# A change to a kernel

A Trainium2 kernel in Tile for eight cores. Each change is traced through the code before it is run; then its result is given, and at the end why.

## The inputs

The reference program's inputs, by name, type and shape, before any split over the cores:

~~~text
x: bfloat16 [16, 128, 96, 96]
L0_conv_ln1_w: bfloat16 [128]
L0_conv_ln1_b: bfloat16 [128]
L0_conv_wq: bfloat16 [128, 128]
L0_conv_wk: bfloat16 [128, 128]
L0_conv_wv: bfloat16 [128, 128]
L0_conv_wp: bfloat16 [128, 128]
L0_conv_ln2_w: bfloat16 [128]
L0_conv_ln2_b: bfloat16 [128]
L0_conv_w_in: bfloat16 [512, 128, 1, 1]
L0_conv_w_dw: bfloat16 [512, 1, 3, 3]
L0_conv_w_out: bfloat16 [128, 512, 1, 1]
~~~

## The kernel

This version passes the check below.

~~~python
import concourse.bass as bass
import concourse.tile as tile
from concourse import mybir
from concourse.libnrt import PhysicalAddress, logical_to_physical_core_id
from concourse.kernels.custom_comms.operand import get_peer_info
F32 = mybir.dt.float32
BF = mybir.dt.bfloat16
H16 = mybir.dt.float16
I32 = mybir.dt.int32
ALU = mybir.AluOpType
ACTF = mybir.ActivationFunctionType
ENG = mybir.EngineType
AX = mybir.AxisListType
C, H, W = 128, 96, 96
NT = H * W
IMGS = 2
NCH = 6
CR = H // NCH
CT = CR * W
HT = 384
TT = CT // 128
NB = 4
VW = 100
EPS = 1e-5
P = "L0_conv_"
def input_shard_spec():
    return {"x": (("core_a", "core_b", "hbm"), None, None, None)}
def kernel(tc, ins, outs):
    nc = tc.nc
    x, out = ins["x"], outs[0]
    V, S, G, PE, SP = nc.vector, nc.scalar, nc.gpsimd, nc.tensor, nc.sync
    NK = IMGS * NCH
    chunks = [(i, k) for i in range(IMGS) for k in range(NCH)]
    recv = nc.dram_tensor("recv", [NK, 7, 128, CT], BF)
    import contextlib
    with contextlib.ExitStack() as ctx:
        const = ctx.enter_context(tc.tile_pool(name="const", bufs=1))
        work = ctx.enter_context(tc.tile_pool(name="work", bufs=2))
        psum = ctx.enter_context(tc.tile_pool(name="psum", bufs=2, space=bass.MemoryType.PSUM))
        turn = [0]
        def pair(dt=F32):
            w = 512 if dt == F32 else 1024
            turn[0] += 1
            return psum.tile([128, 2, w], dt, name="pair", tag=f"pair{turn[0] % 3}", bufs=1)
        def one(dt=F32):
            w = 512 if dt == F32 else 1024
            return psum.tile([128, w], dt, name="one", tag="one", bufs=1)
        xs = [const.tile([128, NT], BF, name=f"x{i}") for i in range(IMGS)]
        def load_x(n):
            i, k = chunks[n]
            xi = x[i].rearrange("c h w -> c (h w)")
            SP.dma_start(out=xs[i][:, k * CT:(k + 1) * CT], in_=xi[:, k * CT:(k + 1) * CT])
        wqkv = const.tile([128, 4, 128], BF, name="wqkv")
        w_in = work.tile([128, NB, 128], BF, name="w_in", tag="fe", bufs=1)
        w_dw = const.tile([128, NB, 3, 3], BF, name="w_dw")
        w_out = work.tile([128, 512], BF, name="w_out", tag="X", bufs=1)
        lnp_b = const.tile([128, 4], BF, name="lnp_b")
        load_x(0)
        load_x(1)
        SP.dma_start(out=w_in[:], in_=ins[P + "w_in"].rearrange("(b o) i p q -> o b (i p q)", b=NB))
        SP.dma_start(out=w_dw[:], in_=ins[P + "w_dw"].rearrange("(b o) i y z -> o b (i y) z", b=NB))
        load_x(2)
        for n, key in enumerate(("ln1_w", "ln1_b", "ln2_w", "ln2_b")):
            SP.dma_start(out=lnp_b[:, n:n + 1], in_=ins[P + key].rearrange("(c o) -> c o", o=1))
        load_x(3)
        for n, key in enumerate(("wq", "wk", "wv", "wp")):
            SP.dma_start(out=wqkv[:, n, :], in_=ins[P + key][:, :])
        load_x(4)
        SP.dma_start(out=w_out[:], in_=ins[P + "w_out"].rearrange("o i p q -> o (i p q)"))
        for n in range(5, NK):
            load_x(n)
        ident = const.tile([128, 128], BF, name="ident")
        identf = const.tile([128, 128], F32, name="identf")
        identh = const.tile([128, 128], H16, name="identh")
        G.memset(identf[:], 0.0)
        G.affine_select(out=identf[:], in_=identf[:], compare_op=ALU.not_equal, fill=1.0, base=0,
                        pattern=[[-1, 128]], channel_multiplier=1)
        cmat = const.tile([128, 128], BF, name="cmat")
        V.tensor_scalar(out=cmat[:], in0=identf[:], scalar1=-1.0 / 128, scalar2=None, op0=ALU.add)
        V.tensor_copy(out=ident[:], in_=identf[:])
        V.tensor_copy(out=identh[:], in_=identf[:])
        onesd = const.tile([128, 1], BF, name="onesd")
        V.memset(onesd[:], 1.0 / 128)
        onesf = const.tile([128, 1], F32, name="onesf")
        V.memset(onesf[:], 1.0)
        nhalf = const.tile([128, TT], F32, name="nhalf")
        G.memset(nhalf[:], -0.5)
        mask = const.tile([128, 8, 16], F32, name="mask")
        G.memset(mask[:], 0.0)
        G.affine_select(out=mask[:], in_=mask[:], compare_op=ALU.is_ge, fill=-1e30, base=0,
                        pattern=[[-16, 8], [0, 16]], channel_multiplier=1)
        G.affine_select(out=mask[:], in_=mask[:], compare_op=ALU.is_ge, fill=-1e30, base=15,
                        pattern=[[16, 8], [0, 16]], channel_multiplier=-1)
        lnp = const.tile([128, 4], F32, name="lnp")
        ln1w, ln1b, ln2w, ln2b = (lnp[:, n:n + 1] for n in range(4))
        st_ = {}
        def ln_center(key, src, p):
            if p == 0:
                st_[key] = [work.tile([128, CT], BF, name="xc", bufs=3)]
            xc = st_[key][0]
            ps = pair()
            for h in range(2):
                o = (2 * p + h) * HT
                PE.matmul(ps[:, h, 0:HT], lhsT=cmat[:], rhs=src[:, o:o + HT], start=True, stop=True)
            S.copy(xc[:, 2 * p * HT:2 * (p + 1) * HT].rearrange("c (h t) -> c h t", h=2), ps[:, :, 0:HT])
        def ln_square(key, first):
            xc = st_[key][0]
            sq = work.tile([128, CT], BF, name="sq", bufs=2)
            if first:
                V.tensor_tensor(out=sq[:], in0=xc[:], in1=xc[:], op=ALU.mult)
            else:
                S.activation(sq[:], xc[:], ACTF.Square)
            st_[key].append(sq)
        def ln_rstd(key, first):
            xc, sq = st_[key]
            vp = one()
            for j in range(TT):
                PE.matmul(vp[:, j:j + 1], lhsT=sq[:, j * 128:(j + 1) * 128], rhs=onesd[:], start=True, stop=True)
            ve = work.tile([128, TT], F32, name="ve", bufs=3)
            V.tensor_scalar(out=ve[:], in0=vp[:, 0:TT], scalar1=EPS, scalar2=None, op0=ALU.add)
            r = work.tile([128, TT], F32, name="r", bufs=3)
            if first:
                S.activation(r[:], ve[:], ACTF.Sqrt)
                V.reciprocal(ve[:], r[:])
                r = ve
            else:
                G.tensor_tensor(out=r[:], in0=ve[:], in1=nhalf[:], op=ALU.pow)
            R = work.tile([128, TT, 128], BF, name="R", bufs=2)
            G.tensor_copy(out=R[:], in_=r[:].unsqueeze(2).to_broadcast([128, TT, 128]))
            st_[key] = [xc, R]
        def ln_apply(key, dst, p):
            xc, R = st_.pop(key) if p else st_[key]
            ps = pair()
            for h in range(2):
                for t in range(3):
                    PE.matmul(ps[:, h, t * 128:(t + 1) * 128], lhsT=R[:, (2 * p + h) * 3 + t, :],
                              rhs=ident[:], start=True, stop=True)
            sl = slice(2 * p * HT, 2 * (p + 1) * HT)
            V.tensor_tensor(out=dst[:, sl].rearrange("c (h t) -> c h t", h=2),
                            in0=xc[:, sl].rearrange("c (h t) -> c h t", h=2),
                            in1=ps[:, :, 0:HT], op=ALU.mult)
        zb = [const.tile([128, H + 2, W], BF, name=f"z{i}") for i in range(IMGS)]
        for i in range(IMGS):
            G.memset(zb[i][:, 0, :], 0.0)
            G.memset(zb[i][:, H + 1, :], 0.0)
        def zrows(i, k):
            return zb[i][:, 1 + k * CR:1 + (k + 1) * CR, :].rearrange("c h w -> c (h w)")
        def xcols(i, k):
            return xs[i][:, k * CT:(k + 1) * CT]
        XW = 132
        gps, xTs = {}, {}
        def p1_a(n):
            for p in range(2):
                ln_center(n, xcols(*chunks[n]), p)
        def p1_sq(n):
            ln_square(n, True)
        def p1_b(n):
            ln_rstd(n, True)
        def p1_c0(n):
            ln_apply(n, zrows(*chunks[n]), 0)
        def p1_c1(n):
            ln_apply(n, zrows(*chunks[n]), 1)
        def p1_d(n):
            zz = zrows(*chunks[n])
            ps = pair(BF)
            for j in range(TT):
                PE.transpose(ps[:, j // 6, (j % 6) * 128:(j % 6 + 1) * 128], zz[:, j * 128:(j + 1) * 128], ident[:])
            xT = xTs[n] = work.tile([128, TT, XW], BF, name="xT", tag="Sm", bufs=3)
            V.memset(xT[:, :, 128:129], 1.0)
            S.copy(xT[:, :, 0:128].rearrange("p (a b) c -> p a b c", a=2),
                   ps[:, :, 0:768].rearrange("p a (b c) -> p a b c", c=128))
        def p1_e(n):
            i, k = chunks[n]
            xT = xTs.pop(n)
            if k == 0:
                gps[i] = psum.tile([128, 512], F32, name="gram", tag="gram", bufs=1)
            for j in range(TT):
                PE.matmul(gps[i][:, 0:129], lhsT=xT[:, j, 0:128], rhs=xT[:, j, 0:129],
                          start=k == 0 and j == 0, stop=k == NCH - 1 and j == TT - 1)
        aw = {}
        def attn_weights():
            V.tensor_copy(out=lnp[:], in_=lnp_b[:])
            tp = pair(BF)
            for n in range(4):
                PE.transpose(tp[:, 0, n * 128:(n + 1) * 128], wqkv[:, n, :], ident[:])
            wT = work.tile([128, 2, 128], F32, name="wqkT", tag="pr", bufs=1)
            V.tensor_copy(out=wT[:], in_=tp[:, 0, 0:256].rearrange("p (a b) -> p a b", a=2))
            wpT = const.tile([128, 128], F32, name="wpT")
            V.tensor_copy(out=wpT[:], in_=tp[:, 0, 384:512])
            wvf = const.tile([128, 128], F32, name="wvf")
            V.tensor_copy(out=wvf[:], in_=wqkv[:, 2, :])
            aT = const.tile([128, 256], F32, name="aT")
            V.tensor_scalar(out=aT[:], in0=wT[:].rearrange("p a b -> p (a b)"), scalar1=ln1w, scalar2=None, op0=ALU.mult)
            bp = one()
            PE.matmul(bp[0:1, 0:256], lhsT=ln1b, rhs=wT[:].rearrange("p a b -> p (a b)"), start=True, stop=True)
            brow = const.tile([1, 256], F32, name="brow")
            V.tensor_copy(out=brow[:], in_=bp[0:1, 0:256])
            aw.update(wpT=wpT, wvf=wvf, aT=aT, brow=brow)
        mts = {}
        def attention(i):
            aT, brow, wpT, wvf = (aw[n] for n in ("aT", "brow", "wpT", "wvf"))
            gs = work.tile([128, 129], F32, name="gs", bufs=1)
            V.tensor_copy(out=gs[:], in_=gps[i][:, 0:129])
            ps = one()
            PE.matmul(ps[0:1, 0:128], lhsT=gs[:, 128:129], rhs=identf[:], start=True, stop=True)
            srow = work.tile([1, 128], F32, name="srow", bufs=1)
            V.tensor_copy(out=srow[:], in_=ps[0:1, 0:128])
            yield
            ps = one()
            PE.matmul(ps[:, 0:256], lhsT=gs[:, 0:128], rhs=aT[:], start=True, stop=False)
            PE.matmul(ps[:, 0:256], lhsT=srow[:], rhs=brow[:], start=False, stop=True)
            qk = work.tile([128, 256], F32, name="qk", bufs=1)
            V.tensor_copy(out=qk[:], in_=ps[:, 0:256])
            yield
            ps = one()
            PE.matmul(ps[0:1, 0:256], lhsT=gs[:, 128:129], rhs=aT[:], start=True, stop=True)
            qk0 = work.tile([1, 256], F32, name="qk0", bufs=1)
            V.scalar_tensor_tensor(out=qk0[:], in0=brow[:], scalar=float(NT), in1=ps[0:1, 0:256], op0=ALU.mult, op1=ALU.add)
            pr = work.tile([128, 256], F32, name="pr", tag="pr", bufs=1)
            V.tensor_tensor(out=pr[:], in0=qk[:], in1=aT[:], op=ALU.mult)
            pr0 = work.tile([1, 256], F32, name="pr0", bufs=1)
            V.tensor_tensor(out=pr0[:], in0=qk0[:], in1=brow[:], op=ALU.mult)
            yield
            ps = one()
            for n in range(2):
                PE.matmul(ps[:, n:n + 1], lhsT=pr[:, n * 128:(n + 1) * 128], rhs=onesf[:], start=True, stop=False)
                PE.matmul(ps[:, n:n + 1], lhsT=pr0[:, n * 128:(n + 1) * 128], rhs=onesf[0:1, :], start=False, stop=True)
            n2 = work.tile([128, 2], F32, name="n2", bufs=1)
            V.tensor_scalar(out=n2[:], in0=ps[:, 0:2], scalar1=1e-24, scalar2=None, op0=ALU.max)
            rn = work.tile([128, 2], F32, name="rn", bufs=1)
            G.tensor_tensor(out=rn[:], in0=n2[:], in1=nhalf[:, 0:2], op=ALU.pow)
            rq = work.tile([128, 1], F32, name="rq", bufs=1)
            V.tensor_scalar(out=rq[:], in0=rn[:, 0:1], scalar1=0.25, scalar2=None, op0=ALU.mult)
            yield
            ps = one()
            PE.matmul(ps[:, 0:128], lhsT=qk[:, 128:256], rhs=aT[:, 0:128], start=True, stop=False)
            PE.matmul(ps[:, 0:128], lhsT=qk0[:, 128:256], rhs=brow[:, 0:128], start=False, stop=True)
            st = work.tile([128, 128], F32, name="st", tag="st", bufs=1)
            V.tensor_scalar(out=st[:], in0=ps[:, 0:128], scalar1=rn[:, 1:2], scalar2=None, op0=ALU.mult)
            yield
            ps = one()
            PE.matmul(ps[:, 0:128], lhsT=st[:], rhs=identf[:], start=True, stop=True)
            lg = work.tile([128, 128], F32, name="lg", tag="lg", bufs=1)
            V.scalar_tensor_tensor(out=lg[:], in0=ps[:, 0:128], scalar=rq[:], in1=mask[:].rearrange("p a b -> p (a b)"),
                                   op0=ALU.mult, op1=ALU.add)
            mx = work.tile([128, 1], F32, name="mx", bufs=1)
            V.tensor_reduce(out=mx[:], in_=lg[:], axis=AX.X, op=ALU.max, negate=True)
            ex = work.tile([128, 128], F32, name="ex", bufs=1)
            sm = work.tile([128, 1], F32, name="sm", bufs=1)
            S.activation(ex[:], lg[:], ACTF.Exp, bias=mx[:], accum_out=sm[:])
            rs = work.tile([128, 1], F32, name="rs", bufs=1)
            V.reciprocal(rs[:], sm[:])
            at = work.tile([128, 128], F32, name="at", tag="lg", bufs=1)
            V.tensor_scalar(out=at[:], in0=ex[:], scalar1=rs[:], scalar2=None, op0=ALU.mult)
            yield
            ps = one()
            PE.matmul(ps[:, 0:128], lhsT=at[:], rhs=wpT[:], start=True, stop=True)
            t1 = work.tile([128, 128], F32, name="t1", tag="st", bufs=1)
            V.tensor_copy(out=t1[:], in_=ps[:, 0:128])
            yield
            ps = one()
            PE.matmul(ps[:, 0:128], lhsT=wvf[:], rhs=t1[:], start=True, stop=True)
            mf = work.tile([128, 128], F32, name="mf", bufs=1)
            V.tensor_copy(out=mf[:], in_=ps[:, 0:128])
            mt = const.tile([128, 128], BF, name=f"mt{i}")
            V.tensor_scalar(out=mt[:], in0=ps[:, 0:128], scalar1=ln1w, scalar2=None, op0=ALU.mult)
            yield
            ps = one()
            PE.matmul(ps[:, 0:1], lhsT=mf[:], rhs=ln1b, start=True, stop=True)
            cst = const.tile([128, 1], F32, name=f"cst{i}")
            V.tensor_copy(out=cst[:], in_=ps[:, 0:1])
            mts[i] = (mt, cst)
            yield
        UT = const.tile([128, NB, 18, 128], H16, name="UT")
        woT = const.tile([128, NB, 128], BF, name="woT")
        def ffn_weights():
            wf = const.tile([128, NB, 3, 3], F32, name="wf")
            V.tensor_copy(out=wf[:], in_=w_dw[:])
            u = const.tile([128, NB, 6, 3], F32, name="u")
            g0, g1, g2 = (wf[:, :, n, :] for n in range(3))
            t = const.tile([128, NB, 3], F32, name="ut")
            def ts(o, i0, s):
                V.tensor_scalar(out=o, in0=i0, scalar1=s, scalar2=None, op0=ALU.mult)
            def stt(o, i0, s, i1):
                V.scalar_tensor_tensor(out=o, in0=i0, scalar=s, in1=i1, op0=ALU.mult, op1=ALU.add)
            ts(u[:, :, 0, :], g0, 0.25)
            V.tensor_tensor(out=t[:], in0=g0, in1=g2, op=ALU.add)
            ts(t[:], t[:], -1.0 / 6)
            stt(u[:, :, 1, :], g1, -1.0 / 6, t[:])
            stt(u[:, :, 2, :], g1, 1.0 / 6, t[:])
            t2 = const.tile([128, NB, 3], F32, name="ut2")
            ts(t2[:], g0, 1.0 / 24)
            stt(t2[:], g2, 1.0 / 6, t2[:])
            stt(u[:, :, 3, :], g1, 1.0 / 12, t2[:])
            stt(u[:, :, 4, :], g1, -1.0 / 12, t2[:])
            V.tensor_copy(out=u[:, :, 5, :], in_=g2)
            for b in range(NB):
                for g in range(3):
                    wu = work.tile([128, 6, 128], H16, name="wu", tag="h768", bufs=2)
                    ug = u[:, b, 2 * g:2 * g + 2, :].rearrange("p a b -> p (a b)")
                    G.tensor_tensor(out=wu[:], in0=w_in[:, b, :].unsqueeze(1).to_broadcast([128, 6, 128]),
                                    in1=ug.unsqueeze(2).to_broadcast([128, 6, 128]), op=ALU.mult)
                    yield
                    ps = pair(H16)[:, 0, :]
                    for n in range(6):
                        PE.transpose(ps[:, n * 128:(n + 1) * 128], wu[:, n, :], identh[:])
                    S.copy(UT[:, b, g * 6:(g + 1) * 6, :].rearrange("p a c -> p (a c)"), ps[:, 0:768])
            tp = one(BF)
            for b in range(NB):
                PE.transpose(tp[:, b * 128:(b + 1) * 128], w_out[:, b * 128:(b + 1) * 128], ident[:])
            V.tensor_copy(out=woT[:].rearrange("p a b -> p (a b)"), in_=tp[:, 0:512])
        def p2_a(n, p):
            i, k = chunks[n]
            mt, cst = mts[i]
            zz, xk = zrows(i, k), xcols(i, k)
            ps = pair()
            for h in range(2):
                o = (2 * p + h) * HT
                PE.matmul(ps[:, h, 0:HT], lhsT=mt[:], rhs=zz[:, o:o + HT], start=True, stop=True)
            xv = xk[:, 2 * p * HT:2 * (p + 1) * HT].rearrange("c (h t) -> c h t", h=2)
            V.scalar_tensor_tensor(out=xv, in0=ps[:, :, 0:HT], scalar=cst[:], in1=xv, op0=ALU.add, op1=ALU.add)
        def p2_b(n, p):
            ln_center(("2", n), xcols(*chunks[n]), p)
        def p2_sq(n, first=False):
            ln_square(("2", n), first)
        def p2_c(n, first=False):
            ln_rstd(("2", n), first)
        def p2_d(n, p, eng=G):
            zz = zrows(*chunks[n])
            ln_apply(("2", n), zz, p)
            if p:
                eng.tensor_scalar(out=zz, in0=zz, scalar1=ln2w, scalar2=ln2b, op0=ALU.mult, op1=ALU.add)
        Vt = [const.tile([128, 6, 4, VW], H16, name=f"V{n}") for n in range(2)]
        for t in Vt:
            G.memset(t[:, :, :, 0:2], 0.0)
            G.memset(t[:, :, :, 98:100], 0.0)
        def v_chunk(n, eng=G):
            i, k = chunks[n]
            vt = Vt[n % 2]
            z = zb[i]
            r0 = k * CR
            def fourth_rows(r):
                return z[:, r:r + 13, :][:, 0:13:4, :]
            def vo(j):
                return vt[:, j, :, 2:98]
            z4 = work.tile([128, 2, 4, W], H16, name="z4", tag="h768", bufs=2)
            fe = work.tile([128, 2, 4, W], H16, name="fe", tag="fe", bufs=1)
            for e in range(2):
                V.tensor_scalar(out=z4[:, e], in0=fourth_rows(r0 + 1 + e), scalar1=4.0, scalar2=None, op0=ALU.mult)
            for e in range(2):
                V.tensor_tensor(out=fe[:, e], in0=fourth_rows(r0 + 3 + e), in1=z4[:, e], op=ALU.subtract)
            eng.tensor_tensor(out=vo(1), in0=fe[:, 1], in1=fe[:, 0], op=ALU.add)
            eng.tensor_tensor(out=vo(2), in0=fe[:, 1], in1=fe[:, 0], op=ALU.subtract)
            yield
            D = work.tile([128, 4, 4, W], H16, name="D", bufs=1)
            V.tensor_tensor(out=D[:].rearrange("c i t w -> c t i w"),
                            in0=z[:, r0 + 2:r0 + 18, :].rearrange("c (t i) w -> c t i w", i=4),
                            in1=z[:, r0:r0 + 16, :].rearrange("c (t i) w -> c t i w", i=4), op=ALU.subtract)
            D2 = work.tile([128, 4, W], H16, name="D2", bufs=1)
            V.tensor_scalar(out=D2[:], in0=D[:, 1], scalar1=2.0, scalar2=None, op0=ALU.mult)
            eng.tensor_tensor(out=vo(3), in0=D[:, 2], in1=D2[:], op=ALU.add)
            eng.tensor_tensor(out=vo(4), in0=D[:, 2], in1=D2[:], op=ALU.subtract)
            yield
            D4 = work.tile([128, 2, 4, W], H16, name="D4", tag="h768", bufs=2)
            V.tensor_scalar(out=D4[:], in0=D[:, 0:2], scalar1=4.0, scalar2=None, op0=ALU.mult)
            for n, j in enumerate((0, 5)):
                V.tensor_tensor(out=vo(j), in0=D[:, 2 + n], in1=D4[:, n], op=ALU.subtract)
            yield
        h3s, sms = {}, {}
        def unit(n, b, g):
            if b == 0 and g == 0:
                h3s[n] = work.tile([128, 4, NB, HT], BF, name="h3", tag="h3", bufs=2)
            if b % 2 == 0 and g == 0:
                sms[n, b // 2] = work.tile([128, 6, 2, HT], H16, name="Sm", tag="Sm", bufs=3)
            vt, Sm = Vt[n % 2], sms[n, b // 2]
            low = Sm[:, 0:4].rearrange("c (a e) b t -> c a e b t", e=2)
            js, dst = (((1, 2), low[:, :, 0, b % 2]), ((3, 4), low[:, :, 1, b % 2]), ((5, 0), Sm[:, 4:6, b % 2]))[g]
            ps = pair()
            for h, j in enumerate(js):
                for dx in range(3):
                    PE.matmul(ps[:, h, 0:HT], lhsT=UT[:, b, j * 3 + dx, :], rhs=vt[:, j, :, 1 + dx:97 + dx],
                              start=dx == 0, stop=dx == 2)
            S.copy(dst, ps[:, :, 0:HT])
        def combine(n, s, b=None):
            Sm = sms[n, s]
            w = HT if b is not None else 2 * HT
            Q = work.tile([128, 5, 2 * HT], H16, name="Q", bufs=1)[:, :, 0:w]
            X = work.tile([128, 2, 2 * HT], H16, name="X", tag="X", bufs=1)[:, :, 0:w]
            M = Sm[:, :, b, :] if b is not None else Sm[:].rearrange("c s b t -> c s (b t)")
            V.tensor_tensor(out=Q[:, 0:3:2], in0=M[:, 0:2], in1=M[:, 2:4], op=ALU.subtract)
            G.tensor_scalar(out=X[:, 0], in0=Q[:, 2], scalar1=2.0, scalar2=0.0, op0=ALU.mult, op1=ALU.add)
            yield
            V.tensor_tensor(out=Q[:, 1:5:3], in0=M[:, 0:2], in1=M[:, 2:4], op=ALU.add)
            G.tensor_scalar(out=X[:, 1], in0=Q[:, 4], scalar1=4.0, scalar2=0.0, op0=ALU.mult, op1=ALU.add)
            yield
            V.tensor_scalar(out=Q[:, 3], in0=Q[:, 2], scalar1=8.0, scalar2=None, op0=ALU.mult)
            yield
            V.tensor_tensor(out=M[:, 2:4], in0=Q[:, 0:2], in1=Q[:, 3:5], op=ALU.add)
            yield
            V.tensor_tensor(out=M[:, 4:6], in0=M[:, 2:4], in1=M[:, 4:6], op=ALU.add)
            yield
            V.tensor_tensor(out=M[:, 0:2], in0=Q[:, 0:2], in1=X, op=ALU.add)
            yield
        def gelu(n, s, e, b=None):
            Sm = sms[n, s]
            bs = slice(0, 2) if b is None else slice(b, b + 1)
            S.activation(h3s[n][:, 2 * e:2 * e + 2, 2 * s + bs.start:2 * s + bs.stop, :], Sm[:, 4 * e:4 * e + 2, bs], ACTF.Gelu)
        def project(n, p):
            i, k = chunks[n]
            h3 = h3s[n]
            xr = xcols(i, k).rearrange("c (t i w) -> c i t w", i=4, w=W)
            slots, rows = (((3, 2), slice(0, 4, 3)), ((0, 1), slice(1, 3)))[p]
            ps = pair()
            for h, q in enumerate(slots):
                for b in range(NB):
                    PE.matmul(ps[:, h, 0:HT], lhsT=woT[:, b, :], rhs=h3[:, q, b, :], start=b == 0, stop=b == NB - 1)
            V.tensor_tensor(out=xr[:, rows], in0=ps[:, :, 0:HT].rearrange("c a (t w) -> c a t w", w=W),
                            in1=xr[:, rows], op=ALU.add)
        def project_rows(n):
            i, k = chunks[n]
            h3 = h3s[n]
            pss = [pair(), pair()]
            def mm(p, b):
                for h in range(2):
                    t = slice((2 * p + h) * W, (2 * p + h + 1) * W)
                    PE.matmul(pss[p][:, h, 0:W], lhsT=woT[:, b, :], rhs=h3[:, 3, b, t], start=b == 0, stop=False)
                    PE.matmul(pss[p][:, h, W:4 * W].rearrange("c (i w) -> c i w", w=W), lhsT=woT[:, b, :],
                              rhs=h3[:, 0:3, b, t], start=False, stop=b == NB - 1)
            for b in range(NB - 1):
                for p in range(2):
                    mm(p, b)
            yield
            for p in range(2):
                mm(p, NB - 1)
                xv = xcols(i, k)[:, 2 * p * HT:2 * (p + 1) * HT].rearrange("c (h t) -> c h t", h=2)
                V.tensor_tensor(out=xv, in0=pss[p][:, :, 0:HT], in1=xv, op=ALU.add)
                yield
        outv = out.rearrange("n c h w -> n c (h w)")
        def peer_of(arm, rank):
            return PhysicalAddress.from_phys(
                logical_to_physical_core_id(arm.logical - arm.logical % 8 + rank, arm.node_id_4), node_id=arm.node_id_4)
        ND = NK - 2
        HC = CT // 2
        pieces = [(n, 0, CT) for n in range(ND)] + [(n, p * HC, HC) for n in range(ND, NK) for p in range(2)]
        spare = [zb[0][:].rearrange("c h w -> c (h w)"), xs[0], zb[1][:].rearrange("c h w -> c (h w)")]
        places = [[(0, 0, 7)], [(1, 0, 7)], [(2, 0, 7)], [(0, 7, 5), (1, 7, 2)]]
        lands = [t[:, 0:12 * HC] for t in spare]
        def landing(q):
            if q < ND:
                return [recv[q, r] for r in range(7)]
            return [spare[t][:, (a + r) * HC:(a + r + 1) * HC] for t, a, w in places[q - ND] for r in range(w)]
        def send(cc, q):
            n, o, w = pieces[q]
            i, k = chunks[n]
            ob = xcols(i, k)[:, o:o + w]
            sem = cc.sems[q if q < ND else q - ND]
            for arm in tc.SwitchCoreId([ENG.Pool, ENG.SP]):
                rank = arm.logical % 8
                if rank:
                    peer = get_peer_info(arm.pa, peer_of(arm, 0))
                    cc.remote_dma(landing(q)[rank - 1], ob, remote_sem=sem, pid=peer.peer_pid,
                                  routing_id=peer.peer_routing_id, dma_engine_mask=peer.peer_dma_mask)
                else:
                    SP.dma_start(out=outv[i, :, k * CT + o:k * CT + o + w], in_=ob)
                    if q in (0, ND):
                        cc.wait_entry_barrier(synchronizes=[recv[0]] if q == 0 else lands)
        def collect(cc, q):
            n, o, w = pieces[q]
            i, k = chunks[n]
            sem = cc.sems[q if q < ND else q - ND]
            for arm in tc.SwitchCoreId([ENG.Pool, ENG.SP]):
                if arm.logical % 8 == 0:
                    total = sum(get_peer_info(peer_of(arm, r), arm.pa).peer_dma_mask.bit_count() for r in range(1, 8))
                    dst = outv.rearrange("(r a) c t -> a r c t", a=IMGS)[i, 1:8, :, k * CT + o:k * CT + o + w]
                    if q < ND:
                        cc.wait_inc(sem, total, acquire=[recv[q]])
                        SP.dma_start(out=dst, in_=recv[q])
                        continue
                    srcs = [spare[t][:, a * HC:(a + m) * HC] for t, a, m in places[q - ND]]
                    cc.wait_inc(sem, total, acquire=srcs)
                    r = 0
                    for (_, _, m), src in zip(places[q - ND], srcs):
                        SP.dma_start(out=dst[r:r + m].rearrange("r c t -> c r t"), in_=src.rearrange("c (r t) -> c r t", r=m))
                        r += m
        def run(gen, steps):
            for _ in range(steps):
                if next(gen, gen) is gen:
                    return
        weights = ffn_weights()
        att = [attention(0), attention(1)]
        T2 = 12
        ENGS = {ENG.PE, ENG.Activation, ENG.DVE, ENG.Pool}
        with tc.manual_schedule(engines=ENGS):
            for t in range(T2 + 5):
                if t == 3:
                    attn_weights()
                def p1(d, stage):
                    if 0 <= t - d < NK:
                        stage(t - d)
                def p2(d, stage, *args):
                    if 0 <= t - T2 - d < 3:
                        stage(t - T2 - d, *args)
                def side(k):
                    if 10 <= t < T2:
                        run(att[0], 1)
                    if t >= NK + 4 and k > 2:
                        run(att[1], 1)
                p2(0, p2_a, 0)
                p2(0, p2_a, 1)
                p1(0, p1_a)
                side(0)
                p2(1, p2_b, 0)
                p2(1, p2_b, 1)
                if t < T2 + 5:
                    p2(3, p2_d, 0, V)
                p1(2, p1_c0)
                side(1)
                p2(2, p2_c, True)
                p1(1, p1_b)
                side(2)
                p1(3, p1_d)
                side(3)
                p2(3, p2_d, 1, V)
                p1(2, p1_c1)
                p2(1, p2_sq, True)
                p1(0, p1_sq)
                side(4)
                p1(4, p1_e)
                side(5)
                if t >= 6:
                    run(weights, 1 if t < T2 - 2 else 2)
                if t == T2 - 1:
                    run(att[0], 99)
            run(weights, 99)
            run(v_chunk(0, V), 9)
            with contextlib.ExitStack() as open_cc:
                cc = open_cc.enter_context(tc.collective(replica_groups=[list(range(8))], shared_outs=[recv[:]], sems=ND))
                prev = iter(())
                def finish(m):
                    project(m, 1)
                    if m < ND:
                        send(cc, m)
                    else:
                        for p in range(2):
                            send(cc, m + p)
                EARLY = NK - 3
                for n in range(NK - 1):
                    m2 = n + 2 if n + 2 < NK else None
                    m3 = n + 3 if n + 3 < NK else None
                    vg = v_chunk(n + 1)
                    def at():
                        if n < 2:
                            run(att[1], 1)
                    unit(n, 0, 0)
                    run(prev, 2)
                    if m3:
                        p2_a(m3, 0)
                    at()
                    unit(n, 0, 1)
                    run(prev, 1)
                    if m3:
                        p2_a(m3, 1)
                    run(prev, 1)
                    unit(n, 0, 2)
                    if n:
                        gelu(n - 1, 0, 1)
                    at()
                    if m2:
                        p2_d(m2, 0)
                    run(prev, 1)
                    if 1 < n <= EARLY:
                        project(n - 2, 0)
                    unit(n, 1, 0)
                    if m2:
                        p2_d(m2, 1)
                    run(prev, 1)
                    unit(n, 1, 1)
                    if m3:
                        p2_b(m3, 0)
                    if n:
                        gelu(n - 1, 0, 0)
                    at()
                    unit(n, 1, 2)
                    run(vg, 1)
                    if n:
                        gelu(n - 1, 1, 1)
                    if 1 < n <= EARLY:
                        finish(n - 2)
                    run(vg, 1)
                    if m3:
                        p2_b(m3, 1)
                    unit(n, 2, 0)
                    comb = combine(n, 0)
                    run(comb, 1)
                    run(comb, 1)
                    at()
                    unit(n, 2, 1)
                    if m3:
                        p2_sq(m3)
                    run(vg, 1)
                    run(comb, 1)
                    unit(n, 2, 2)
                    if n:
                        gelu(n - 1, 1, 0)
                    run(comb, 1)
                    if n >= EARLY:
                        project(n - 1, 0)
                    unit(n, 3, 0)
                    run(comb, 1)
                    at()
                    if n > 1:
                        collect(cc, n - 2)
                    if n >= EARLY:
                        finish(n - 1)
                    unit(n, 3, 1)
                    if m3:
                        p2_c(m3)
                    run(comb, 1)
                    prev = combine(n, 1)
                    unit(n, 3, 2)
                n = NK - 1
                collect(cc, ND - 1)
                open_cc.close()
                cc = open_cc.enter_context(tc.collective(replica_groups=[list(range(8))], shared_outs=lands, sems=4,
                                                         stream="tail"))
                unit(n, 0, 0)
                run(prev, 3)
                gelu(n - 1, 0, 1)
                unit(n, 0, 1)
                run(prev, 1)
                unit(n, 0, 2)
                run(prev, 2)
                gelu(n - 1, 0, 0)
                unit(n, 1, 0)
                unit(n, 1, 1)
                gelu(n - 1, 1, 1)
                unit(n, 1, 2)
                gelu(n - 1, 1, 0)
                comb = combine(n, 0)
                run(comb, 2)
                unit(n, 2, 0)
                project(n - 1, 0)
                unit(n, 2, 1)
                finish(n - 1)
                run(comb, 9)
                unit(n, 2, 2)
                for p in range(2):
                    collect(cc, ND + p)
                unit(n, 3, 0)
                gelu(n, 0, 1)
                unit(n, 3, 1)
                gelu(n, 0, 0)
                comb = combine(n, 1, 0)
                run(comb, 3)
                unit(n, 3, 2)
                run(comb, 9)
                for e in (1, 0):
                    gelu(n, 1, e, 0)
                run(combine(n, 1, 1), 9)
                out_rows = project_rows(n)
                run(out_rows, 1)
                for e in (1, 0):
                    gelu(n, 1, e, 1)
                for p in range(2):
                    run(out_rows, 1)
                    send(cc, ND + 2 + p)
                for p in range(2):
                    collect(cc, ND + 2 + p)
~~~

## The check

Each version is built for the chip and then run in the instruction-level simulator with its race detector on. The run must end, and the outputs must be finite and agree with the reference within bounds. A version can fail by a data race, a semaphore race, a deadlock, NaN or inf, wrong values, a read of memory that it has not written, or a refusal by the build. The simulator fills memory that was never written with NaN and refuses most reads of bytes that still belong to an earlier tile. Tile gives a tile its slot at its first write; tiles of one tag take their slots in the order in which the code first writes them, while other ready work may be reordered; a deadlock over slots is found when the kernel is built.

## Change 1, to the kernel above

~~~diff
--- before.py
+++ after.py
@@ -56,9 +56,9 @@
         w_out = work.tile([128, 512], BF, name="w_out", tag="X", bufs=1)
         lnp_b = const.tile([128, 4], BF, name="lnp_b")
         load_x(0)
-        load_x(1)
         SP.dma_start(out=w_in[:], in_=ins[P + "w_in"].rearrange("(b o) i p q -> o b (i p q)", b=NB))
         SP.dma_start(out=w_dw[:], in_=ins[P + "w_dw"].rearrange("(b o) i y z -> o b (i y) z", b=NB))
+        load_x(1)
         load_x(2)
         for n, key in enumerate(("ln1_w", "ln1_b", "ln2_w", "ln2_b")):
             SP.dma_start(out=lnp_b[:, n:n + 1], in_=ins[P + key].rearrange("(c o) -> c o", o=1))
@@ -488,20 +488,21 @@
                     return
         weights = ffn_weights()
         att = [attention(0), attention(1)]
-        T2 = 12
+        T2 = NK + 2
         ENGS = {ENG.PE, ENG.Activation, ENG.DVE, ENG.Pool}
         with tc.manual_schedule(engines=ENGS):
-            for t in range(T2 + 5):
-                if t == 3:
+            for t in range(T2 + 4):
+                if t == 4:
                     attn_weights()
                 def p1(d, stage):
                     if 0 <= t - d < NK:
                         stage(t - d)
                 def p2(d, stage, *args):
-                    if 0 <= t - T2 - d < 3:
-                        stage(t - T2 - d, *args)
+                    for m in range(3):
+                        if t - T2 - d == m // 2:
+                            stage(m, *args)
                 def side(k):
-                    if 10 <= t < T2:
+                    if NK <= t < T2:
                         run(att[0], 1)
                     if t >= NK + 4 and k > 2:
                         run(att[1], 1)
@@ -511,8 +512,7 @@
                 side(0)
                 p2(1, p2_b, 0)
                 p2(1, p2_b, 1)
-                if t < T2 + 5:
-                    p2(3, p2_d, 0, V)
+                p2(3, p2_d, 0, V)
                 p1(2, p1_c0)
                 side(1)
                 p2(2, p2_c, True)
@@ -527,8 +527,9 @@
                 side(4)
                 p1(4, p1_e)
                 side(5)
-                if t >= 6:
-                    run(weights, 1 if t < T2 - 2 else 2)
+                run(weights, 2 if t in (1, 2) or t > T2 else 1 if t == 0 or t == 3 or t >= T2 else 0)
+                if t == NCH + 3:
+                    run(att[0], 1)
                 if t == T2 - 1:
                     run(att[0], 99)
             run(weights, 99)
~~~

### Trace

1. The hunks, in order.
 - Loads: `load_x(1)` moves behind the `w_in` and `w_dw` DMAs. It touches `xs[0]`, `w_in` (tag "fe") and `w_dw`.
 - `T2 = NK + 2` = 14, the loop becomes `range(T2 + 4)` (t = 0..17), and `attn_weights()` moves to t == 4.
 - `p2` now runs m when `t - T2 - d == m // 2`, so chunks 0 and 1 share a trip. Tags xc (3), sq (2), R (2), ve/r (3), pair and one are touched.
 - `side` window becomes t = 12, 13.
 - The guard on `p2_d` p=0 is dropped.
 - `weights` steps are redistributed, touching wu (tag "h768", 2), pair and `UT`. One step of `att[0]` is added at t == NCH + 3 = 9, touching gram, gs, srow and one.

2. Loads: does any reader lose its writer? The same DMAs are issued with the same sources and destinations. The slots of "fe" and "X" still go first to `w_in` and `w_out`. Chunk 1's columns are first read by `p1_a(1)`, which Tile orders after its DMA. No DMA waits on compute here. Closed.

3. Gram: `gps[1]` (tag "gram", bufs=1) is first written by `p1_e(6)` at t = 10. With the window moved to t = 12, would nobody have read `gps[0]` by then? `p1_e(5)` runs at t = 9, and behind it in the same trip comes `if t == NCH + 3: run(att[0], 1)`, whose step does `V.tensor_copy(out=gs[:], in_=gps[i][:, 0:129])`. The copy precedes t = 10 in program order, so the slot is freed. That added line closes it.

4. `aw` is filled at t = 4, and the first `attention` step runs at t = 9. gs and srow then stay live until t = 12, but both belong only to `attention`, and `att[1]` starts at t = 16. Steps of `att[0]`: 1 at t = 9, 6 at t = 12, the rest at t = 13. It has nine yields, so `mts[0]` exists before `p2_a` at t = 14.
 `att[1]`: k = 3, 4, 5 at t = 16 and 17 give six steps. The last gram matmul, `p1_e(11)`, is at t = 15, before them. The main loop's ten `at()` calls finish it well before `p2_a(6)` at n = 3.

5. Weights: 1, 2, 2, 1 at t = 0..3 gives six; 1 at t = 14; 2 each at t = 15, 16, 17 gives 13. `ffn_weights` has twelve yields, and the thirteenth call does the `w_out` transposes. While paused from t = 3 to 14, one wu is written and unread in "h768". The other users, z4 and D4, come in `v_chunk` after the loop. The paused generator holds no PSUM tile, since `ps = pair(H16)` follows the yield. `UT` and `woT` are complete before `unit(0, 0, 0)`. "fe" passes from `w_in` to fe only in `v_chunk(0)`, after the last wu. Closed.

6. The p2 timetable.
 - `p2_a`: m = 0, 1 at t = 14; m = 2 at t = 15.
 - `p2_b` and `p2_sq`: t = 15, 15, 16.
 - `p2_c`: t = 16, 16, 17.
 - `p2_d`: t = 17 for m = 0, 1; m = 2 would be t = 18, outside the loop.
 Is chunk 2 lost? The main loop at n = 0 has m2 = 2 and runs `p2_d(m2, 0)` and `p2_d(m2, 1)`, so it is done there exactly once. `v_chunk(0, V)` reads padded rows 0 to 17, chunk 0 and the first row of chunk 1; both are finished at t = 17. The dropped guard was true on every trip.

7. Slots for the doubled chunks.
 - xc (3): the last p1 user is `p1_c1(11)` at t = 13. m = 0, 1 take slots at t = 15 and m = 2 at t = 16: three live. `p2_b(3, 0)` in the main loop follows `p2_d(2, 1)`.
 - sq (2): two at t = 15. At t = 16 `p2_c` reads both before `p2_sq(2)` writes a third.
 - `one` (1): each vp is read by `V.tensor_scalar(out=ve[:]...` before the next. ve/r: three at most.

8. R (bufs=2): m = 0, 1 take both slots at t = 16. At t = 17 the order is `p2_d` p=0 for both, then `p2_c(2)`, then `p2_d` p=1 for both. The third R is therefore written in program order before the last readers of the first. Is that a deadlock?
 The blocked instruction is `G.tensor_copy(out=R[:], ...)` on Pool. It needs R of m = 0 released, which means the PE matmuls of `ln_apply(("2", 0), zz, 1)`.
 PE before them at t = 17: the vp matmuls for m = 2 (sq from t = 16), then `side(3)`, step four of `att[1]`, reading pr and pr0 made at t = 16. Neither needs Pool's blocked copy.

9. That step also has `G.tensor_tensor(out=rn[:], ...)`, queued on Pool behind the blocked copy, and `V.tensor_scalar(out=rq[:], in0=rn[:, 0:1]...`, so V stalls too. Does the PE need V past that point? Pair order from t = 16 up to m = 1's second half at t = 17: c1, c2, w1, w2, A, B, C, A'. C, m = 0's second half, takes the bank of w2, whose reader is the `S.copy` into `UT` at t = 16. ScalarE depends on nothing blocked there. Hence C is issued, its matmuls end, R of m = 0 is released, and Pool, then rn, then V go on. A' needs A, read by V in `p2_d` p=0, ahead of the stall. There is no cycle between the engines' queues.

10. What remains is how the build treats this. `tc.manual_schedule(engines=ENGS)` names engines, which suits a per-engine order. Its implementation is not printed. A strictly global order would stick on this R. Under per-engine order R's first writes keep their code order (m = 0, 1, 2), so the slot rule is kept.

11. Values: `st_` is keyed by ("2", m); p=0 only reads the entry and p=1 pops it, so interleaving chunks 0 and 1 is safe. `p2_a(m)` reads z of its chunk at t = 14 or 15, and `p2_d` overwrites it later. No new operand form, tile or shape appears, so space and engine legality are unchanged.

12. Weighing: every moved read has its writer ahead of it, and the counts of generator steps are sufficient. The riskiest access is the third R write at t = 17, closed by the PE matmuls in `ln_apply`, which wait on neither Pool nor the stalled V. The forecast is a pass, with a slot deadlock at build as the residual risk.

Verdict before the run: it passes the check (chance of passing: 77 in 100).

### Result

The version passed the check.

## Why change 1 passed

A near version deadlocked:

~~~text
concourse.bass_interp.DeadlockException: Deadlock detected!
Tile gram_926 (needed by I-927, InstMatmult from kernel.py::178) is waiting for a slot of tag 'gram' (without tag= or offset=, a tile's tag is its name) of pool 'psum' (bufs=1); all of that tag's slots are held by gram_475.
If the tiles on a line above must be live at the same time, raise bufs= for their tag or give some of them another tag.
Core 0, ins I-928, InstMatmult from kernel.py::178 deadlocked waiting for instruction I-927, InstMatmult from kernel.py::178 to start in instruction I-928
[cut]
~~~

From that version to this one:

~~~diff
--- before.py
+++ after.py
@@ -529,4 +529,6 @@
                 side(5)
                 run(weights, 2 if t in (1, 2) or t > T2 else 1 if t == 0 or t == 3 or t >= T2 else 0)
+                if t == NCH + 3:
+                    run(att[0], 1)
                 if t == T2 - 1:
                     run(att[0], 99)
~~~

The weakest place is the Gram tile: `tag="gram", bufs=1`, with one tile per image. `p1_e(6)` is chunk 0 of image 1. It runs at t = 10 and first writes `gps[1]`, which needs `gps[0]`'s slot. That slot is free only once `V.tensor_copy(out=gs[:], in_=gps[i][:, 0:129])` has read it.

In the kernel before the change, `if 10 <= t < T2` let `side(0)` issue that copy at t = 10, ahead of `p1(4, p1_e)`. The change moves the window to t = 12. The added lines `if t == NCH + 3:` and `run(att[0], 1)` issue the copy at t = 9, just after `p1_e(5)` ends image 0's sum.

Without them the near version stops with gram_926 waiting while gram_475 (likely image 0's tile) holds the only slot. The copy then stands at t = 12. On VectorE it lies behind, for example, t = 11's multiply in `ln_apply`, which needs PE results queued behind the blocked matmul I-927, so neither moves.

The deciding rule comes from the message and the code: a tag with one slot takes a second tile only after the first tile's last reader, and under the manual schedule that reader must not stand behind work that waits for the new first write.

On a chip. No chip run of this version is shown, and a pass in the simulator leaves that open.

The trace in hindsight. The forecast was right. Step 3 decided it: it recounted `p1_e(6)` at t = 10 and `p1_e(5)` at t = 9, and named the added line that frees the slot, the fault the near version shows. Recounted and agreeing: nine yields in `attention`, ten `at()` calls, thirteen weight calls against twelve yields, and the `pair` order of step 9. Step 10 rested on the unprinted `tc.manual_schedule`; the pass settles that the third R, written in program order ahead of the first R's last readers, builds and runs. No second fault was named.

To carry over. When a schedule change delays the stage that reads a tile whose tag has bufs=1, find the trip at which the next tile of that tag is first written, and check that the old tile's last read is issued before it.
